# Gated transformer layers: self-attention, cross-attention, MLP and a final cross-attention

A Trainium2 kernel in raw Bass, and a series of changes to it. Each change is traced through the code, then its result is given.

The kernel runs the groups `own`, `cross`, `mlp` and `last`; a pipeline of token or context chunks projects queries, keys and values, and each attention then walks over 16 heads of width 8. Queries and keys are held as three bfloat16 parts in DRAM, and SyncE loads each head into `qh`, `qm` and `kh`, two buffers each. TensorE computes score chunks for the row maxima of coming heads beside the scores of the current head, VectorE reduces them, TensorE transposes the maxima into rows, which VectorE copies out of PSUM, and SyncE stores these as three extra rows of `qh`. ScalarE takes exponentials into `probs`, TensorE multiplies them with `vh`, whose columns of ones give the denominators, and the result goes through `heads_out` to DRAM. All ordering between engines is by explicit semaphores with running counts, most of them continued across the `Fori` loop over pairs of heads.

## The inputs

The reference program's inputs, by name, type and shape:

~~~text
x: float32 [1, 1024, 128]
cond_1024: float32 [1, 128]
ctx_1024: float32 [1, 6404, 128]
L0_xcond_ada_w: float32 [128, 768]
L0_xcond_ada_b: float32 [768]
L0_xcond_qkv_w: float32 [128, 384]
L0_xcond_qkv_b: float32 [384]
L0_xcond_self_o_w: float32 [128, 128]
L0_xcond_self_o_b: float32 [128]
L0_xcond_norm2_g: float32 [128]
L0_xcond_norm2_b: float32 [128]
L0_xcond_q_w: float32 [128, 128]
L0_xcond_q_b: float32 [128]
L0_xcond_kv_w: float32 [128, 256]
L0_xcond_kv_b: float32 [256]
L0_xcond_cross_o_w: float32 [128, 128]
L0_xcond_cross_o_b: float32 [128]
L0_xcond_mlp_w1: float32 [128, 512]
L0_xcond_mlp_b1: float32 [512]
L0_xcond_mlp_w2: float32 [512, 128]
L0_xcond_mlp_b2: float32 [128]
L1_xcond_Wq: float32 [128, 128]
L1_xcond_bq: float32 [128]
L1_xcond_Wkv: float32 [128, 256]
L1_xcond_bkv: float32 [256]
L1_xcond_Wp: float32 [128, 128]
L1_xcond_bp: float32 [128]
L1_xcond_Wss_q: float32 [128, 256]
L1_xcond_bss_q: float32 [256]
L1_xcond_Wss_kv: float32 [128, 256]
L1_xcond_bss_kv: float32 [256]
~~~

## The kernel

This version passes the check below. Parts that the changes do not touch are left out, as marked.

~~~python
from contextlib import ExitStack
import concourse.bass as bass
from concourse import mybir
ALU = mybir.AluOpType
ACT = mybir.ActivationFunctionType
AX_X = mybir.AxisListType.X
F32 = mybir.dt.float32
BF16 = mybir.dt.bfloat16
P = 128
HEADS = 16
DH = P // HEADS
QN = 1024
QT = QN // P
HALF = 512
CTX = 6404
SCALE = float(DH) ** -0.5
PARTS = 3
BLOCK = 32
MROW = PARTS * BLOCK
KROWS = MROW + PARTS
VW = 32
MCH = 1024
def ceil_div(a, b):
    return -(-a // b)
def batches(units):
    return [list(range(u, min(u + 4, units))) for u in range(0, units, 4)]
class Attention:
    def __init__(self, name, keys, ahead, turn):
        self.name, self.keys, self.ahead = name, keys, ahead
        self.kt = ceil_div(keys, P)
        self.units = 2 * self.kt
        self.batches = batches(self.units)
        self.nb = len(self.batches)
        self.lookahead = 1 if self.nb < 8 else 3
        self.max_chunks = [(t, c, min(MCH, keys - c)) for c in range(0, keys, MCH) for t in range(QT)]
        self.per_tile = ceil_div(keys, MCH)
        n = len(self.max_chunks)
        chunks = lambda dh, a, b: [("chunk", dh, c) for c in range(a, b)]
        following = lambda dh: chunks(dh + 1, 0, turn) + [("turn", dh, None)] + chunks(dh + 1, turn, ahead)
        self.first = chunks(0, 0, n) + following(0)
        self.beside = chunks(1, ahead, n) + following(1)
        self.beside_last = chunks(1, ahead, n) + [("turn", 1, None)]
        self.first_turn = self.first.index(("turn", 0, None))
        self.turn = self.beside.index(("turn", 1, None))
        self.last_turn = self.beside_last.index(("turn", 1, None))
        self.small = 2 * keys <= CTX
        self.max_keys = keys if self.small else 0
        self.pieces = [(0, self.kt)] if self.small else [(a, min(a + 13, self.kt)) for a in range(0, self.kt, 13)]
        assert self.turn < len(self.beside) * (self.nb - 1) // self.nb
        assert self.nb % 2 == 0 and self.nb > self.lookahead and ahead <= QT
    def number(self, h, e):
        return len(self.first) + len(self.beside) * h + e
    def events_at(self, b, events):
        n = len(self.beside)
        return [(e, events[e]) for e in range(n * b // self.nb, n * (b + 1) // self.nb) if e < len(events)]
class Chunk:
    def __init__(self, source, first, rows, eps, scale, shift, projections=(), values=None, mlp=False):
        self.source, self.first, self.rows, self.eps = source, first, rows, eps
        self.scale, self.shift = scale, shift
        self.projections, self.values, self.mlp = projections, values, mlp
        self.tiles = [min(P, rows - a) for a in range(0, rows, P)]
BIAS_ROWS = ["L0_xcond_ada_b", "L0_xcond_qkv_b", "L0_xcond_norm2_g", "L0_xcond_norm2_b", "L0_xcond_q_b",
             "L0_xcond_kv_b", "L0_xcond_mlp_b1", "L1_xcond_bq", "L1_xcond_bkv", "L1_xcond_bss_q",
             "L1_xcond_bss_kv", "cond_1024"]
def pixart_program(nc, a, out):
    col, n = {}, 0
    for name in BIAS_ROWS:
        size = 1
        for s in a[name].shape:
            size *= s
        col[name] = n
        n += size // P
    NCOL = n
    attentions = {"own": Attention("own", QN, 5, 1), "cross": Attention("cross", CTX, 8, 2),
                  "last": Attention("last", CTX, 8, 2)}
    dram = {}
    for n, at in attentions.items():
        dram[n, "q"] = nc.dram_tensor(f"{n}_q_parts", (PARTS, P, QN), BF16, kind="Internal").ap()
        dram[n, "k"] = nc.dram_tensor(f"{n}_k_parts", (PARTS, P, at.keys), BF16, kind="Internal").ap()
        dram[n, "o"] = nc.dram_tensor(f"{n}_heads_out", (2, 2, P, QN), F32, kind="Internal").ap()
    with ExitStack() as ctx:
        def sb(name, shape, dt=F32):
            return ctx.enter_context(nc.sbuf_tensor(name, shape, dt))
        sems = {}
        def sem(name):
            if name not in sems:
                sems[name] = ctx.enter_context(nc.semaphore(name))
            return sems[name]
        ps = ctx.enter_context(nc.psum_tensor("ps", [P, 8, HALF], F32))
        S_BANK, O_BANK, M_BANK = 0, 2, 4
        T_BANK, J_BANK, V_BANK = 0, 2, 4
        KTILES = attentions["cross"].kt
        kh = [sb(f"kh{i}", [P, KTILES * P], BF16) for i in range(2)]
        qh = [sb(f"qh{i}", [P, QN], BF16) for i in range(2)]
        qm = [sb(f"qm{i}", [P, QN], BF16) for i in range(2)]
        v_all = sb("v_all", [P, KTILES, P])
        vh = [sb(f"vh{i}", [P, KTILES, VW]) for i in range(2)]
        probs = sb("probs", [P, 2, 4, HALF])
        heads_out = [sb(f"heads_out{i}", [P, HALF]) for i in range(2)]
        max_part = [sb(f"max_part{i}", [P, QT, ceil_div(CTX, MCH)]) for i in range(2)]
        neg_max = sb("neg_max", [P, QT])
        max_rest = sb("max_rest", [P, QT])
        max_parts = sb("max_parts", [P, PARTS, QT], BF16)
        max_rows = [sb(f"max_rows{i}", [PARTS * QT, P], BF16) for i in range(2)]
        nd = sb("nd", [P, 2, 2, QN])
        x = sb("x", [P, QT, P])
        nat = sb("nat", [P, 2, 4, P])
        xh = sb("xh", [P, 2, 4, P])
        h_t = sb("h_t", [P, 2, HALF])
        kf = sb("kf", [P, 2, HALF])
        kr = sb("kr", [P, 2, HALF])
        kp = sb("kp", [P, 2, PARTS, HALF], BF16)
        hid = sb("hid", [P, 4, HALF])
        tmp = sb("tmp", [P, 2, 4, P])
        stats = sb("stats", [P, 4, 6])
# ... lines 116 to 139 left out
        MSA, MLP, SSQ, SSKV = 0, 1, 2, 3
        ab, bq, bk = col["L0_xcond_ada_b"], col["L1_xcond_bss_q"], col["L1_xcond_bss_kv"]
        MODS = [("L0_xcond_ada_w", 0, 1, ab + 0, ab + 1), ("L0_xcond_ada_w", 3, 4, ab + 3, ab + 4),
                ("L1_xcond_Wss_q", 1, 0, bq + 1, bq + 0), ("L1_xcond_Wss_kv", 1, 0, bk + 1, bk + 0)]
        GATES = [2, 5]
        def mod(k):
            return scales[:, k:k + 1], shifts[:, k:k + 1]
        norm2 = (cols[:, col["L0_xcond_norm2_g"]:col["L0_xcond_norm2_g"] + 1],
                 cols[:, col["L0_xcond_norm2_b"]:col["L0_xcond_norm2_b"] + 1])
        plain = (one_cols[:, 0:1], one_cols[:, 1:2])
        def proj(weights, k, bias, k2, dst, first):
            c = col[bias] + k2
            return (w[weights][:, k, :], cols[:, c:c + 1], dst, first)
        def token_chunks(make):
            return [make(f) for f in range(0, QN, HALF)]
        def ctx_chunks(make):
            return [make(f, min(HALF, CTX - f)) for f in range(0, CTX, HALF)]
        GROUPS = {
            "own": token_chunks(lambda f: Chunk(
# ... lines 159 to 178 left out
        ORDER = ["own", "cross", "mlp", "last"]
# ... lines 180 to 220 left out
        ATT = list(attentions)
        def pipeline(group, normalise, turn, project):
            g = GROUPS[group]
            for s in range(-2, len(g)):
                if normalise and s + 2 < len(g):
                    normalise(g[s + 2])
                if turn and 0 <= s + 1 < len(g):
                    turn(g[s + 1])
                if project and s >= 0:
                    project(g[s])
        def chunk_source(c, t):
            if c.source == "x":
                return x[0:c.tiles[t], c.first // P + t, :]
            return nat[0:c.tiles[t], c.load % 2, t, :]
        def head_pairs(eng, slot):
            with eng.Fori(0, HEADS // 2 - 1) as i:
                slot(2 * i, 0, True, True)
                slot(2 * i + 1, 1, True, True)
            slot(HEADS - 2, 0, True, False)
            slot(HEADS - 1, 1, False, False)
        block = ctx.enter_context(nc.Block())
        @block.sync
        def _(sp):
            for name in BIAS_ROWS:
                v = a[name]
                v = v.rearrange("o (r p) -> (o r) p", p=P) if len(v.shape) == 2 else v.rearrange("(r p) -> r p", p=P)
                sp.dma_start(rows[col[name]:col[name] + v.shape[0], :], v).then_inc(sem("rows_loaded"), 16)
            sp.dma_start(x[:, :, :], x_dram).then_inc(sem("x_loaded"), 16)
            for name, t in w.items():
                src = a[name].rearrange("(t p) n -> p t n", p=P) if name == "L0_xcond_mlp_w2" else \
                    a[name].rearrange("p (t n) -> p t n", n=P)
                sp.dma_start(t[:, :, :], src).then_inc(sem("weights_loaded"), 16)
            for n, v in (("gate0", a["L0_xcond_ada_b"][2 * P:3 * P]), ("gate1", a["L0_xcond_ada_b"][5 * P:6 * P]),
                         ("self_o", a["L0_xcond_self_o_b"]), ("cross_o", a["L0_xcond_cross_o_b"]),
                         ("mlp", a["L0_xcond_mlp_b2"]), ("last", a["L1_xcond_bp"])):
                sp.dma_start(wide[n][:, :], v.partition_broadcast(P)).then_inc(sem("wide_loaded"), 16)
            def load_ctx(c):
                if c.source != "ctx":
                    return
                if c.load >= 2:
                    prev = next(d for d in all_chunks if d.source == "ctx" and d.load == c.load - 2)
                    sp.wait_ge(sem("turned"), prev.i + 1)
                s = sem(f"ctx_loaded{c.load % 2}")
                full = c.rows // P
                sp.dma_start(nat[:, c.load % 2, 0:full, :],
                             ctx_dram[c.first:c.first + full * P, :].rearrange("(t p) n -> p t n", p=P)).then_inc(s, 16)
                if c.rows % P:
                    sp.dma_start(nat[0:c.rows % P, c.load % 2, full, :],
                                 ctx_dram[c.first + full * P:c.first + c.rows, :]).then_inc(s, 16)
            def store_parts(c):
                if c.mlp:
                    return
                for k, (_, _, dst, first) in zip(range(c.pj, c.pj_upto), c.projections):
                    sp.wait_ge(sem("parts_ready"), k_ready[k])
                    sp.dma_start(dst[:, :, first:first + c.rows].rearrange("j f n -> f j n"),
                                 kp[:, k % 2, :, 0:c.rows]).then_inc(sem(f"parts_stored{k % 2}"), 16)
            def attention(at):
                S = lambda n: sem(f"{at.name}_{n}")
                q_parts, k_parts, o_dram = (dram[at.name, n] for n in "qko")
                def load_keys(h, p, j0, behind, signal):
                    c0, c1 = at.pieces[j0][0] * P, min(at.pieces[j0][1] * P, at.keys)
                    for j in range(PARTS):
                        for r in range(PARTS):
                            sp.dma_start(kh[p][BLOCK * j + DH * r:BLOCK * j + DH * (r + 1), behind + c0:behind + c1],
                                         k_parts[j, bass.ds(h * DH, DH), c0:c1]).then_inc(S(signal), 16)
                def load_queries(h, p, to, signal):
                    for j in range(PARTS):
                        for r in range(PARTS):
                            sp.dma_start(to[p][BLOCK * j + DH * r:BLOCK * j + DH * (r + 1), :],
                                         q_parts[r, bass.ds(h * DH, DH), :]).then_inc(S(signal), 16)
                def load_for_max(h, p):
                    load_queries(h, p, qm, f"for_max{p}")
                    if at.small:
                        load_keys(h, p, 0, at.max_keys, f"for_max{p}")
                def store_max(p, number, heads_before):
                    sp.wait_ge(S("max_free"), number + 1 + 2)
                    for j in range(PARTS):
                        if j == PARTS - 1:
                            sp.wait_ge(S("heads_stored"), 8 * 16 * heads_before + 16)
                        sp.dma_start(qh[p][MROW + j:MROW + j + 1, :].rearrange("o (t q) -> o t q", q=P),
                                     max_rows[p][QT * j:QT * (j + 1), :]).then_inc(S(f"max_loaded{p}"), 16)
                for k, n in enumerate(stores_upto[at.name]):
                    sp.wait_ge(sem(f"parts_stored{k}"), 16 * n)
                sp.wait_ge(sem("zeroed"), 1)
                for h in range(2):
                    load_for_max(h, h)
                    for j in range(len(at.pieces)):
                        load_keys(h, h, j, 0, f"keys{h}_{j}")
                    load_queries(h, h, qh, f"queries{h}")
                store_max(0, at.first_turn, 0)
                def slot(h, p, has_next, has_next2):
                    if has_next2:
                        sp.wait_ge(S("max_scored"), at.number(h, 0))
                        load_for_max(h + 2, p)
                        for j, piece in enumerate(at.pieces[:-1]):
                            sp.wait_ge(S("scored"), at.units * h + 2 * piece[1])
                            load_keys(h + 2, p, j, 0, f"keys{p}_{j}")
                    if has_next:
                        store_max(1 - p, at.number(h, at.turn if has_next2 else at.last_turn), h)
                    if has_next2:
                        sp.wait_ge(S("scored"), at.units * (h + 1))
                        load_queries(h + 2, p, qh, f"queries{p}")
                        j = len(at.pieces) - 1
                        load_keys(h + 2, p, j, 0, f"keys{p}_{j}")
                    sp.wait_ge(S("closed"), h + 1 + 2)
                    for g in range(4):
                        for n in range(2):
                            rows_of = slice(BLOCK * g + DH * n, BLOCK * g + DH * (n + 1))
                            sp.dma_start(o_dram[g // 2, n, bass.ds(h * DH, DH), (g % 2) * HALF:(g % 2 + 1) * HALF],
                                         heads_out[p][rows_of, :]).then_inc(S("heads_stored"), 16)
                head_pairs(sp, slot)
                sp.wait_ge(S("heads_stored"), 8 * 16 * HEADS + 16)
                for g in range(2):
                    for n in range(2):
                        sp.dma_start(nd[:, g, n, :], o_dram[g, n, :, :]).then_inc(S("sums_loaded"), 16)
            pipeline("own", load_ctx, None, store_parts)
            attention(attentions["own"])
            pipeline("cross", load_ctx, None, store_parts)
            attention(attentions["cross"])
            pipeline("last", load_ctx, None, store_parts)
            attention(attentions["last"])
            for t in range(2):
                sp.wait_ge(sem("tokens_done"), 2 * len(ATT) - 1 + t)
                sp.dma_start(out_dram[:, 4 * t:4 * t + 4, :], tmp[:, t, :, :]).then_inc(sem("out_stored"), 16)
            sp.wait_ge(sem("out_stored"), 32)
        @block.gpsimd
        def _(pool):
            nc.gpsimd.memset(ident[:, :], 0.0).then_inc(sem("pool"), 1)
            nc.gpsimd.memset(ident16[:, :], 0.0).then_inc(sem("pool"), 1)
            pool.wait_ge(sem("pool"), 2)
            for t in (ident, ident16):
                nc.gpsimd.affine_select(out=t[:, :], in_=t[:, :], compare_op=ALU.not_equal, fill=1.0, base=0,
                                        pattern=[[-1, P]], channel_multiplier=1).then_inc(sem("identities"), 1)
# ... lines 354 to 357 left out
            for i in range(2):
                nc.gpsimd.memset(vh[i][:, 0:KTILES - 1, DH:2 * DH], 1.0).then_inc(sem("pool"), 1)
                nc.gpsimd.memset(vh[i][0:CTX % P, KTILES - 1, DH:2 * DH], 1.0).then_inc(sem("pool"), 1)
            pool.wait_ge(sem("pool"), 9)
            def attention(at, vj):
                S = lambda n: sem(f"{at.name}_{n}")
                def copy_values(h, p):
                    nc.gpsimd.tensor_copy(vh[p][:, 0:at.kt, 0:DH], v_all[:, 0:at.kt, bass.ds(h * DH, DH)]
                                          ).then_inc(S("values"), 1)
                pool.wait_ge(sem("values_out"), vj)
                copy_values(0, 0)
                copy_values(1, 1)
                def slot(h, p, has_next, has_next2):
                    if has_next2:
                        pool.wait_ge(S("summed"), at.nb * (h + 1) + 2)
                        copy_values(h + 2, p)
                head_pairs(pool, slot)
            attention(attentions["own"], GROUPS["own"][-1].vj_upto)
            attention(attentions["cross"], GROUPS["cross"][-1].vj_upto)
            attention(attentions["last"], GROUPS["last"][-1].vj_upto)
        @block.scalar
        def _(act):
# ... lines 380 to 382 left out
            def root(c):
                if c.eps is None:
                    return
                act.wait_ge(sem("variances"), c.norm_upto)
                r = c.tiles[0]
                nc.scalar.activation(sd[0:r, 0:len(c.tiles)], sd[0:r, 0:len(c.tiles)], ACT.Sqrt).then_inc(sem("roots"), 1)
            def evacuate_turned(c):
                act.wait_ge(sem("turned"), c.i + 1)
                if c.i == 0:
                    act.wait_ge(sem("mods_ready"), 3)
                if c.i >= 2:
                    old = all_chunks[c.i - 2]
                    if old.values is not None:
                        act.wait_ge(sem("valued"), old.vj_upto)
                    else:
                        act.wait_ge(sem("projected"), old.pj_upto)
                nc.scalar.activation(h_t[:, c.i % 2, 0:c.rows], ps[:, T_BANK + c.i % 2, 0:c.rows], ACT.Identity,
                                     bias=c.shift, scale=c.scale).then_inc(sem("h_t_ready"), 1)
            def evacuate_projected(c):
                if c.mlp:
                    for f in range(4):
# ... lines 404 to 407 left out
                        nc.scalar.activation(hid[:, f, :], ps[:, J_BANK + (c.pj + f) % 2, :], ACT.Gelu_apprx_tanh,
                                             bias=cols[:, b1:b1 + 1]).then_inc(sem("projected_free"), 1)
                    return
                for k, (_, bias, _, _) in zip(range(c.pj, c.pj_upto), c.projections):
                    act.wait_ge(sem("projected"), k + 1)
# ... lines 413 to 417 left out
            def attention(at):
                S = lambda n: sem(f"{at.name}_{n}")
                def exps(h, b):
                    act.wait_ge(S("summed"), at.nb * h + b + 1)
                    for n, u in enumerate(at.batches[b]):
                        act.wait_ge(S("scored"), at.units * h + u + 1)
                        nc.scalar.activation(probs[:, b % 2, n, :], ps[:, S_BANK + u % 2, :], ACT.Exp,
                                             scale=SCALE).then_inc(S("exps"), 1)
                def close(h, p):
                    act.wait_ge(S("summed"), at.nb * (h + 1) + 2)
                    nc.scalar.activation(heads_out[p][:, :], ps[:, O_BANK + p, :], ACT.Copy).then_inc(S("closed"), 1)
                for b in range(at.lookahead):
                    exps(0, b)
                def slot(h, p, has_next, has_next2):
                    for b in range(at.lookahead, at.nb):
                        exps(h, b)
                    if has_next:
                        for b in range(at.lookahead):
                            exps(h + 1, b)
                    close(h, p)
# ... lines 438 to 446 left out
        def _(dve):
            chain = [0]
            def link(ins):
                chain[0] += 1
                ins.then_inc(sem("dve_chain"), 1)
                dve.wait_ge(sem("dve_chain"), chain[0])
# ... lines 453 to 471 left out
            link(nc.vector.tensor_tensor(silu[:, 3:4], silu[:, 2:3], cols[:, cc:cc + 1], ALU.mult))
            nc.vector.tensor_copy(silu_wide[:, :], silu[:, 3:4].broadcast_to([P, P])).then_inc(sem("silu_ready"), 1)
            dve.wait_ge(sem("mods_product"), 1)
            for k, (_, _, _, cb, cs) in enumerate(MODS):
                link(nc.vector.tensor_tensor(shifts[:, k:k + 1], ps[:, 1, k:k + 1], cols[:, cb:cb + 1], ALU.add))
                link(nc.vector.tensor_tensor(scales[:, 4 + k:5 + k], ps[:, 1, 4 + k:5 + k], cols[:, cs:cs + 1], ALU.add))
            nc.vector.tensor_scalar_add(scales[:, 0:4], scales[:, 4:8], 1.0).then_inc(sem("mods_ready"), 1)
            dve.wait_ge(sem("wide_loaded"), 16 * len(wide))
            for k in range(2):
                nc.vector.tensor_tensor(gates[:, k, :], ps[:, 2, k * P:(k + 1) * P], wide[f"gate{k}"][:, :],
# ... lines 482 to 535 left out
            def product_out(bank, half, bias, gate, done, value):
                src = ps[:, bank, :].rearrange("p (t n) -> p t n", n=P)
                y, xs = tmp[:, half, :, :], x[:, 4 * half:4 * half + 4, :]
                link(nc.vector.tensor_tensor(y, src, wide[bias][:, :].unsqueeze(1).broadcast_to([P, 4, P]), ALU.add))
                if gate is not None:
                    link(nc.vector.tensor_tensor(y, y, gates[:, gate, :].unsqueeze(1).broadcast_to([P, 4, P]), ALU.mult))
                nc.vector.tensor_tensor(y if bias == "last" else xs, y, xs, ALU.add).then_inc(sem(done), 1)
                dve.wait_ge(sem(done), value)
            def attention(at, v_bias, out_bias, gate):
                S = lambda n: sem(f"{at.name}_{n}")
                def place(number):
                    return M_BANK + 2 * (number % 2)
                def reduce_chunk(number, odd, h, p, c):
                    t, c0, width = at.max_chunks[c]
                    dve.wait_ge(S("max_scored"), number + 1)
                    src = ps[:, place(odd):place(odd) + 2, :].rearrange("p b n -> p (b n)")
                    nc.vector.tensor_reduce(max_part[p][:, t, c0 // MCH:c0 // MCH + 1], src[:, 0:width], AX_X,
                                            ALU.max).then_inc(S("max_free"), 1)
                    if c == len(at.max_chunks) - 1:
                        split_max(number, h, p)
# ... lines 556 to 570 left out
                def keep_turned(number, odd, p):
                    dve.wait_ge(S("max_scored"), number + 1)
                    nc.vector.tensor_copy(max_rows[p][:, :], ps[0:PARTS * QT, place(odd), 0:P // 2].bitcast(BF16)
                                          ).then_inc(S("max_free"), 1)
                def event(number, odd, h, p, what, dh, c):
                    if what == "chunk":
                        reduce_chunk(number, odd, h + dh, (p + dh) % 2, c)
                    else:
                        keep_turned(number, odd, (p + dh) % 2)
                for e, (what, dh, c) in enumerate(at.first):
                    event(e, e, 0, 0, what, dh, c)
                def slot(h, p, has_next, has_next2):
                    if has_next:
                        for e, (what, dh, c) in enumerate(at.beside if has_next2 else at.beside_last):
                            event(at.number(h, e), at.number(p, e), h, p, what, dh, c)
# ... lines 586 to 595 left out
            def bias_col(name, k):
                return cols[:, col[name] + k:col[name] + k + 1]
            pipeline("own", normalise, None, project)
            attention(attentions["own"], bias_col("L0_xcond_qkv_b", 2), "self_o", 0)
            pipeline("cross", normalise, None, project)
            attention(attentions["cross"], bias_col("L0_xcond_kv_b", 1), "cross_o", None)
            pipeline("mlp", normalise, None, project)
            pipeline("last", normalise, None, project)
            attention(attentions["last"], bias_col("L1_xcond_bkv", 1), "last", None)
        @block.tensor
        def _(pe):
            pe.wait_ge(sem("rows_loaded"), 16 * len(BIAS_ROWS))
            pe.wait_ge(sem("identities"), 2)
            nc.tensor.transpose(ps[:, 0, 0:NCOL], rows[0:NCOL, :], ident[0:NCOL, 0:NCOL]).then_inc(sem("cols_turned"), 1)
            pe.wait_ge(sem("weights_loaded"), 16 * len(w))
            pe.wait_ge(sem("silu_ready"), 1)
            for k, (name, b, s, _, _) in enumerate(MODS):
# ... lines 613 to 619 left out
            def turn(c):
                if c.eps is not None:
                    pe.wait_ge(sem("normalised"), c.norm_upto)
                else:
                    pe.wait_ge(sem(f"ctx_loaded{c.load % 2}"), ctx_ready[c.i])
                if c.i >= 2:
                    pe.wait_ge(sem("h_t_ready"), c.i - 1)
                for t, r in enumerate(c.tiles):
                    src = xh[0:r, c.i % 2, t, :] if c.eps is not None else chunk_source(c, t)
                    last = nc.tensor.transpose(ps[:, T_BANK + c.i % 2, t * P:t * P + r], src, ident[0:r, 0:r])
                last.then_inc(sem("turned"), 1)
            def project(c):
                pe.wait_ge(sem("h_t_ready"), c.i + 1)
                src = h_t[:, c.i % 2, 0:c.rows]
                if c.mlp:
# ... lines 635 to 646 left out
                    last.then_inc(sem("valued"), 1)
                    return
                for k, (weights, _, _, _) in zip(range(c.pj, c.pj_upto), c.projections):
                    if k >= 2:
                        pe.wait_ge(sem("projected_free"), k - 1)
                    last = nc.tensor.matmul(ps[:, J_BANK + k % 2, 0:c.rows], weights, src, start=True, stop=True)
                    last.then_inc(sem("projected"), 1)
                if c.values is not None:
                    if c.vj >= 2:
                        pe.wait_ge(sem("values_out"), c.vj - 1)
                    for t, r in enumerate(c.tiles):
                        last = nc.tensor.matmul(ps[0:r, V_BANK + c.vj % 2, t * P:(t + 1) * P],
                                                h_t[:, c.i % 2, t * P:t * P + r], c.values, start=True, stop=True)
                    last.then_inc(sem("valued"), 1)
            def attention(at, weights):
                S = lambda n: sem(f"{at.name}_{n}")
                def place(number):
                    return M_BANK + 2 * (number % 2)
                def max_chunk(number, odd, p, c, loaded):
                    t, c0, width = at.max_chunks[c]
                    if c == 0:
                        pe.wait_ge(S(f"for_max{p}"), 16 * PARTS * PARTS * (2 if at.small else 1) * loaded)
                    if not at.small and t == 0:
                        for j, (a, b) in enumerate(at.pieces):
                            if max(c0 - 1, 0) < b * P and a * P < c0 + width and (c0 == 0 or a * P >= c0):
                                pe.wait_ge(S(f"keys{p}_{j}"), 16 * PARTS * PARTS * loaded)
                    pe.wait_ge(S("max_free"), number + 1)
                    k0 = at.max_keys + c0
                    for n in range(0, width, HALF):
                        m = min(HALF, width - n)
                        last = nc.tensor.matmul(ps[:, place(odd) + n // HALF, 0:m], qm[p][0:MROW, t * P:(t + 1) * P],
                                                kh[p][0:MROW, k0 + n:k0 + n + m], start=True, stop=True)
                    last.then_inc(S("max_scored"), 1)
                def turn_max(number, odd, h):
                    pe.wait_ge(S("max_split"), h + 1)
                    pe.wait_ge(S("max_free"), number + 1)
                    nc.tensor.transpose(ps[0:PARTS * QT, place(odd), 0:P // 2].bitcast(BF16),
                                        max_parts[:, :, :].rearrange("p j t -> p (j t)"), ident16[:, :]
                                        ).then_inc(S("max_scored"), 1)
                def event(number, odd, h, p, what, dh, c, loaded):
                    if what == "chunk":
                        max_chunk(number, odd, (p + dh) % 2, c, loaded[dh])
                    else:
                        turn_max(number, odd, h + dh)
                def ready(p, loaded):
                    pe.wait_ge(S(f"queries{p}"), 16 * PARTS * PARTS * loaded)
                    if at.small:
                        pe.wait_ge(S(f"keys{p}_0"), 16 * PARTS * PARTS * loaded)
                    pe.wait_ge(S(f"max_loaded{p}"), 16 * PARTS * loaded)
                def score(h, p, u):
                    kt, half = u // 2, u % 2
                    pe.wait_ge(S("exps"), at.units * h + u + 1)
                    nc.tensor.matmul(ps[:, S_BANK + u % 2, :], kh[p][0:KROWS, kt * P:(kt + 1) * P],
                                     qh[p][0:KROWS, half * HALF:(half + 1) * HALF], start=True, stop=True
                                     ).then_inc(S("scored"), 1)
                def values(h, p, b):
                    if b == 0:
                        pe.wait_ge(S("values"), h + 1)
                        pe.wait_ge(S("closed"), h + 1)
                    us = at.batches[b]
                    pe.wait_ge(S("exps"), at.units * h + us[-1] + 1 + 2)
                    for n, u in enumerate(us):
                        g = u % 4
                        last = nc.tensor.matmul(ps[BLOCK * g:BLOCK * g + VW, O_BANK + p, :], vh[p][:, u // 2, :],
                                                probs[:, b % 2, n, :], start=(u < 4), stop=(u + 4 >= at.units))
                    last.then_inc(S("summed"), 1)
                for e, (what, dh, c) in enumerate(at.first):
                    event(e, e, 0, 0, what, dh, c, (1, 1))
                ready(0, 1)
                for u in at.batches[0]:
                    score(0, 0, u)
                def slot(h, p, has_next, has_next2, loaded):
                    q = 1 - p
                    events = at.beside if has_next2 else at.beside_last if has_next else []
                    for b in range(at.nb):
                        todo = [(h, p, u) for u in at.batches[b + 1]] if b + 1 < at.nb else []
                        if b + 1 == at.nb and has_next:
                            ready(q, loaded[1])
                            todo = [(h + 1, q, u) for u in at.batches[0]]
                        now = at.events_at(b, events)
                        for part in range(2):
                            for one in todo[2 * part:2 * part + 2]:
# ... lines 729 to 731 left out
                            for e, (what, dh, c) in (now[:2], now[2:])[part]:
                                event(at.number(h, e), at.number(p, e), h, p, what, dh, c, loaded)
                with pe.Fori(0, HEADS // 2 - 1) as i:
                    slot(2 * i, 0, True, True, (None, i + 1, i + 2))
                    slot(2 * i + 1, 1, True, True, (None, i + 2, i + 2))
                slot(HEADS - 2, 0, True, False, (None, HEADS // 2, None))
                slot(HEADS - 1, 1, False, False, None)
                pe.wait_ge(sem("attended"), ATT.index(at.name) + 1)
                for half in range(2):
# ... lines 741 to 745 left out
                if at.name != ATT[-1]:
                    pe.wait_ge(sem("tokens_done"), 2 * ATT.index(at.name) + 2)
            pipeline("own", None, turn, project)
            pe.wait_ge(sem("values_out"), GROUPS["own"][-1].vj_upto)
            attention(attentions["own"], w["L0_xcond_self_o_w"][:, 0, :])
            pipeline("cross", None, turn, project)
            pe.wait_ge(sem("values_out"), GROUPS["cross"][-1].vj_upto)
            attention(attentions["cross"], w["L0_xcond_cross_o_w"][:, 0, :])
            pipeline("mlp", None, turn, project)
            pipeline("last", None, turn, project)
            pe.wait_ge(sem("values_out"), GROUPS["last"][-1].vj_upto)
            attention(attentions["last"], w["L1_xcond_Wp"][:, 0, :])
_INS = ['x', 'cond_1024', 'ctx_1024', 'L0_xcond_ada_w', 'L0_xcond_ada_b', 'L0_xcond_qkv_w', 'L0_xcond_qkv_b',
        'L0_xcond_self_o_w', 'L0_xcond_self_o_b', 'L0_xcond_norm2_g', 'L0_xcond_norm2_b', 'L0_xcond_q_w',
# ... lines 760 to 763 left out
_OUT_SHAPE = (1, 1024, 128)
def kernel(**inputs):
# ... lines 766 to 771 left out
    for name in _INS:
        v = _np.ascontiguousarray(inputs[name])
        arrays[f"in_{name}"] = v
        aps[name] = nc.dram_tensor(f"in_{name}", v.shape, _mybir.dt.from_np(v.dtype), kind="ExternalInput").ap()
    out = nc.dram_tensor("out_0", _OUT_SHAPE, _mybir.dt.float32, kind="ExternalOutput").ap()
# ... lines 777 to 780 left out
~~~

## The check

Each version is built for the chip and then run in the instruction-level simulator with its race detector on. The run must end, and the outputs must be finite and agree with the reference within bounds. A version can fail by a data race (a PSUM bank conflict among them), a semaphore race, a deadlock, NaN or inf, wrong values, a read of memory that it has not written, or a refusal by the build. The simulator fills memory that was never written with NaN and refuses most reads of bytes that still belong to an earlier tile.

## Change 1, to the kernel above

~~~diff
--- before.py
+++ after.py
@@ -665,7 +665,7 @@
                 def max_chunk(number, odd, p, c, loaded):
                     t, c0, width = at.max_chunks[c]
                     if c == 0:
-                        pe.wait_ge(S(f"for_max{p}"), 16 * PARTS * PARTS * (2 if at.small else 1) * loaded)
+                        pe.wait_ge(S(f"for_max{p}"), 16 * PARTS * (2 if at.small else 1) * loaded)
                     if not at.small and t == 0:
                         for j, (a, b) in enumerate(at.pieces):
                             if max(c0 - 1, 0) < b * P and a * P < c0 + width and (c0 == 0 or a * P >= c0):
~~~

In `max_chunk`, the count that TensorE waits for on `for_max{p}` loses one factor of `PARTS`. Two things are to be checked: whether reaching the count means that every DMA of `load_for_max` into `qm[p]`, and into `kh[p]` where `at.small`, has landed, and whether for `loaded` above 1 the count can be reached only by the current head's loads.

In `own`, `load_for_max` calls `load_queries`, nine DMAs, and, since 2 * 1024 is below `CTX` and `at.small` holds, `load_keys`, nine more. Each adds 16, so one head adds 288 to `for_max{p}`. For `loaded` 1 the wait now asks for 16 * 3 * 2 = 96, the worth of six DMAs. SyncE issues all eighteen with no wait between them, and the Trainium skill's page "DMA: Bandwidth & Descriptors" states that completion is not in issue order and that an intermediate count does not tell which bytes landed. Different sets of the eighteen can make up 96.

Even the first six fill only blocks j = 0 and 1 of `qm[0]`. The matmul reads `qm[p][0:MROW, ...]`, block 2 included, and columns of `kh[0]` from 1024 on, which the last nine DMAs write.

For `loaded` 2 the count is 192, already exceeded by head 0's 288, so head 2's loads are not waited for. Chunk 0 of head 0, the first event of `first`, meets the fault earlier, on `for_max0`: its wait can pass while queries and keys are in flight.

Verdict: it fails with a semaphore race.

Result: the version failed with a semaphore race.

~~~text
SemaphoreRace: PE (I-7870) waits for semaphore $108 own_for_max0 >= 96, which can be met by SP (I-95) (incremented it to 16), SP (I-96) (incremented it to 32), SP (I-97) (incremented it to 48), SP (I-98) (incremented it to 64), SP (I-99) (incremented it to 80), SP (I-100) (incremented it to 96) and also by SP (I-100) (incremented it to 96), SP (I-101) (incremented it to 112), SP (I-102) (incremented it to 128), SP (I-103) (incremented it to 144), SP (I-104) (incremented it to 160), SP (I-105) (incremented it to 176): on hardware the wait may pass after either.
~~~

## Change 2, to the kernel above

~~~diff
--- before.py
+++ after.py
@@ -293,10 +293,9 @@
                     if at.small:
                         load_keys(h, p, 0, at.max_keys, f"for_max{p}")
                 def store_max(p, number, heads_before):
+                    sp.wait_ge(S("heads_stored"), 8 * 16 * heads_before + 16)
                     sp.wait_ge(S("max_free"), number + 1 + 2)
                     for j in range(PARTS):
-                        if j == PARTS - 1:
-                            sp.wait_ge(S("heads_stored"), 8 * 16 * heads_before + 16)
                         sp.dma_start(qh[p][MROW + j:MROW + j + 1, :].rearrange("o (t q) -> o t q", q=P),
                                      max_rows[p][QT * j:QT * (j + 1), :]).then_inc(S(f"max_loaded{p}"), 16)
                 for k, n in enumerate(stores_upto[at.name]):
~~~

`store_max` now waits on `heads_stored` once at its start, before the `max_free` wait, instead of just before its last DMA. Two things are to be checked: whether the `heads_stored` count can be reached from increments issued before that call, the initial 16 included, and whether all three DMAs into `qh[p]` still follow the `max_free` wait that covers `max_rows[p]`.

SyncE issues eight stores at the end of each slot, 128 on `heads_stored`, and `store_max` in slot h runs before that slot's stores with `heads_before` equal to h. It asks for 128h + 16, and the 128h belong to heads 0 to h - 1, whose DMAs are already issued. With `heads_before` 0 the wait asks for 16. The kernel above, which passes, asks for the same 16 in the same call after only two of the DMAs; those raise `max_loaded{p}` by 32, while `ready` asks for steps of 48, so the 16 does not depend on them.

`sp.wait_ge(S("max_free"), number + 1 + 2)` still stands directly before the loop, so all three DMAs follow it. VectorE adds one to `max_free` per event, and its queue is strict FIFO by the Trainium skill's page "PSUM — Partial Sum Buffer". The awaited step, 12 for the first turn of `own` at number 9, is thus the increment on the `tensor_copy` of `keep_turned` that fills `max_rows[p]`. Each head's 48 on `max_loaded{p}` are still complete only after both waits, so `ready` for head h + 1 still stands behind the stores of heads 0 to h - 1.

Verdict: it passes the check.

Result: the version passed the check.

## Change 3, to the kernel above

~~~diff
--- before.py
+++ after.py
@@ -71,7 +71,7 @@
         col[name] = n
         n += size // P
     NCOL = n
-    attentions = {"own": Attention("own", QN, 5, 1), "cross": Attention("cross", CTX, 8, 2),
+    attentions = {"own": Attention("own", QN, 6, 1), "cross": Attention("cross", CTX, 8, 2),
                   "last": Attention("last", CTX, 8, 2)}
     dram = {}
     for n, at in attentions.items():
~~~

The `own` attention's `ahead` goes from 5 to 6, so one more maximum chunk of each next head is scheduled early. Two things are to be checked: whether each head's turn is still issued before `ready` waits on `max_loaded`, and whether `number(h, e)` and `number(p, e)` agree in parity, so that TensorE and VectorE use the same `place`, with the longer `first`.

With `ahead` 6, `first` has 8 + 1 + 1 + 5 = 15 events, `beside` 2 + 1 + 1 + 5 = 9 and `beside_last` 2 + 1 = 3. The turn has index 9, 3 and 2 in them, each time after chunk 7 of its head, which calls `split_max`. `events_at` cuts at 2, 4, 6 and 9, so both later turns are issued in b = 1, while `ready` is called in b = 3; the turn in `first` precedes `ready(0, 1)`. `store_max` takes its numbers from the same indices. Event 2 of `beside`, chunk 0 of head h + 2, waits on `for_max{p}`; in the kernel above it is event 3, issued in the same b = 1. SyncE's slot calls `load_for_max(h + 2, p)` before `store_max`, once `max_scored` covers the events before `number(h, 0)`, all chunks of head h among them, so that wait is served before the turn.

`number(h, e)` is 15 + 9h + e and `number(p, e)` is 15 + 9p + e. Since p is h modulo 2, the difference 9(h - p) is even, and `place` uses only the remainder by 2. TensorE and VectorE both pass `at.number(p, e)`. `first` ends at 14, slot 0 runs from 15 to 23 and slot 1 starts at 24, so the places alternate without a gap.

Verdict: it passes the check.

Result: the version passed the check.
